# A change to a kernel

A Trainium2 kernel in raw Bass. Each change is traced through the code before it is run; then its result is given, and at the end why.

## The inputs

From the reference program:

~~~python
kernel_name = 'mk_adaln_d2_jaxref_r8_9ab8e8'
~~~

The reference program's inputs, by name, type and shape:

~~~text
L0_attn_x: float32 [2, 512, 512]
L0_attn_wq: float32 [512, 512]
L0_attn_wk: float32 [512, 128]
L0_attn_wv: float32 [512, 128]
L0_attn_wo: float32 [512, 512]
L0_ffn_A_w: float32 [512, 512]
L0_ffn_B_w: float32 [512, 512]
L0_ffn_Wq_w: float32 [16, 512]
L0_ffn_keys: float32 [64, 16]
L0_c: float32 [2, 512]
L0_wmod: float32 [512, 3072]
L1_attn_codes_attn: int32 [4, 512, 512]
L1_attn_scales_attn: float32 [4, 512, 8]
L1_attn_codes_gu: int32 [2, 1792, 512]
L1_attn_scales_gu: float32 [2, 1792, 8]
L1_attn_codes_down: int32 [512, 1792]
L1_attn_scales_down: float32 [512, 28]
L1_attn_lora_A_h: float32 [6, 16, 512]
L1_attn_lora_A_down: float32 [16, 1792]
L1_attn_lora_B_attn: float32 [4, 512, 16]
L1_attn_lora_B_gu: float32 [2, 1792, 16]
L1_attn_lora_B_down: float32 [512, 16]
L1_ffn_gate_q: int32 [1792, 512]
L1_ffn_gate_absmax: float32 [14336]
L1_ffn_up_q: int32 [1792, 512]
L1_ffn_up_absmax: float32 [14336]
L1_ffn_down_q: int32 [512, 1792]
L1_ffn_down_absmax: float32 [14336]
L1_c: float32 [2, 512]
L1_wmod: float32 [512, 3072]
~~~

## The kernel

This version passes the check below. Parts that the changes do not touch are left out, as marked.

~~~python
from contextlib import ExitStack
import numpy as np
import concourse.bass as bass
from concourse import mybir
F32 = mybir.dt.float32
F32R = mybir.dt.float32r
BF16 = mybir.dt.bfloat16
I32 = mybir.dt.int32
ALU = mybir.AluOpType
ACT = mybir.ActivationFunctionType
AX_X = mybir.AxisListType.X
P = 128
B, S, D = 2, 512, 512
T = B * S
NT = T // P
TB = S // P
KC = D // P
HEADS, GROUPS = 32, 8
HD = D // HEADS
REP = HEADS // GROUPS
KVW = GROUPS * HD
EXPERTS, RANK, TOPK = 64, 8, 16
ROUTER = 16
MLP = 1792
MC = MLP // P
LR = 16
EPS = 1e-5
MASKED = -1e30
COLS = [0, 1, 3, 4]
FIRST = [0, 1]
OTHER_ROWS = [(0, j) for j in range(2, 6)] + [(1, j) for j in range(6)]
RAMP = [
# ... lines 33 to 41 left out
PLANES = [7, 1, 2, 3, 4, 5, 6]
PW = 1024
LBW = 256
N_QKV, N_O = 6, 2
GU0, DN0 = 8, 22
GU1, DN1 = 29, 43
PIECES = 50
PIECES_AT = {2: (0, 1), 5: (2,), 7: (3,), 10: (4,), 12: (5,)}
STACKS = 3
RING = 3
AHEAD = 3
HEADS0_AT = [40, 44, 48, 52]
def ramp_at(n):
    if not 0 <= n < B * GROUPS * TB or n % 4 == 3:
        return None
    return divmod(n // 4 * 3 + n % 4, 8)
PROJECTIONS = [key for b in range(B) for key in [("q", b, h) for h in range(REP)] + [("vt", b), ("k", b), ("v", b)]]
def row_after(i):
    return OTHER_ROWS[i:i + 1]
def column_after(i):
    return [row for row in (row_after(i - 1) if i else []) if row[1] in COLS]
def job_list():
    jobs = []
    def mod(layer, js):
        for j in js:
            jobs.append((("modrow", layer, j), 0))
        for j in js:
            jobs.append((("modcol", layer, j), 0))
    def gates(name):
        for b in range(B):
            jobs.append(((name, b), 0))
    def norm(n):
        for b in range(B):
            for c in range(KC):
                jobs.append((("norm", n, b, c), 1))
# ... lines 77 to 125 left out
def build(nc, a, out):
    jobs = job_list()
    J = {key: n for n, (key, _) in enumerate(jobs)}
    CAST = {}
# ... lines 130 to 132 left out
    with ExitStack() as ctx:
        def sem(name):
            return ctx.enter_context(nc.semaphore(name))
# ... lines 136 to 138 left out
        def sb(name, shape, dt, where=None):
            size = int(np.prod(shape[1:])) * (2 if dt == BF16 else 4)
            if where is None:
                where = at[0]
                at[0] = (where + size + 31) // 32 * 32
            return nc.alloc_sbuf_tensor_at(name, shape, dt, offset=where)
        X = sb("X", [P, NT, D], F32)
        MR = sb("MR", [P, D], F32)
        gab0 = at[0]
        GAB = sb("GAB", [P, B, D], F32)
        MCOL = sb("MCOL", [P, 2, 4, KC, B], F32)
# ... lines 150 to 157 left out
        CT = sb("CT", [P, 2, KC, B], F32)
        ST6 = sb("ST6", [P, NT, 6], F32)
        MV = sb("MV", [P, NT, 2], F32)
        RS = sb("RS", [P, NT], F32)
        SD = sb("SD", [P, NT], F32)
        MX = sb("MX", [P, 2, REP], F32)
        MG = sb("MG", [P, 3, REP], F32)
        HH = sb("HH", [P, KC, T], F32R)
        HL = sb("HL", [P, KC, T], F32R)
        dec0 = at[0]
        CODE = sb("CODE", [P, 2, PW], I32)
        SCALE = sb("SCALE", [P, 2, PW], F32)
        PL = sb("PL", [P, 3, PW], F32)
        ACC = sb("ACC", [P, 2, PW], F32)
        wf0 = at[0]
        WF = sb("WF", [P, 2, PW + LBW], F32)
        R0 = at[0]
        K = 1024
        WM = sb("WM", [P, 3, KC, D], F32, dec0)
        WQKVF = sb("WQKVF", [P, KC, D + 2 * KVW], F32, dec0 + 24 * K)
        WQKVH = sb("WQKVH", [P, KC, D + 2 * KVW], F32R, R0 + 48 * K)
        WQKVL = sb("WQKVL", [P, KC, D + 2 * KVW], F32R, R0 + 60 * K)
        SCT = sb("SCT", [P, 2, KC, 32], F32, wf0)
        MRT = sb("MRT", [P, 2, D], F32, gab0)
        MRG = sb("MRG", [P, 4, D], F32, dec0 + 24 * K)
        GR = sb("GR", [P, D], F32, R0 + 72 * K)
        VT = sb("VT", [P, S], F32, R0 + 74 * K)
        FH = sb("FH", [P, KC, T], F32R, R0)
        FL = sb("FL", [P, KC, T], F32R, R0 + 16 * K)
        KH = sb("KH", [P, T], F32R, R0 + 32 * K)
        KL = sb("KL", [P, T], F32R, R0 + 36 * K)
        V = sb("V", [P, NT, GROUPS, 2, HD], F32, R0 + 40 * K)
        QS = sb("QS", [P, STACKS, REP, S], F32R, R0 + 76 * K)
        KS = sb("KS", [P, STACKS, S], F32R, dec0 + 40 * K)
        PT = sb("PT", [P, 2, TB, REP, P], F32, R0 + 48 * K)
        DG = sb("DG", [P, 2, REP, P], F32R, R0 + 64 * K)
        OT = sb("OT", [P, 2, S], F32, R0 + 68 * K)
        WT = [sb("WT0", [P, PW], F32, R0 + 72 * K), sb("WT1", [P, PW], F32, wf0)]
        NUM = sb("NUM", [P, KC, T], F32, dec0 - 32 * K)
        DEN = sb("DEN", [P, KC, T], F32, dec0 - 16 * K)
        WOF = sb("WOF", [P, KC, D], F32, dec0)
        ATF = sb("ATF", [P, KC, D], F32, dec0 + 8 * K)
        BTF = sb("BTF", [P, KC, D], F32, dec0 + 16 * K)
        WOH = sb("WOH", [P, KC, D], F32R, R0 + 48 * K)
        WOL = sb("WOL", [P, KC, D], F32R, R0 + 56 * K)
        ATH = sb("ATH", [P, KC, D], F32R, R0 + 64 * K)
        ATL = sb("ATL", [P, KC, D], F32R, R0 + 72 * K)
        BTH = sb("BTH", [P, KC, D], F32R, R0 + 80 * K)
        BTL = sb("BTL", [P, KC, D], F32R, R0 + 88 * K)
        RQF = sb("RQF", [P, KC, P], F32, wf0)
        RQH = sb("RQH", [P, KC, P], F32R, wf0 + 2 * K)
        RQL = sb("RQL", [P, KC, P], F32R, wf0 + 4 * K)
        KEYS = sb("KEYS", [ROUTER, EXPERTS], F32, wf0 + 6 * K)
        RQ = sb("RQ", [ROUTER, T], F32, R0)
        SCO = sb("SCO", [P, NT, EXPERTS], F32, R0 + 4 * K)
        SC1 = sb("SC1", [P, NT, EXPERTS], F32, R0 + 6 * K)
        SC2 = sb("SC2", [P, NT, EXPERTS], F32, R0 + 8 * K)
        EX = sb("EX", [P, NT, EXPERTS], F32, R0 + 10 * K)
        T8 = sb("T8", [P, NT, 2, 8], F32, R0 + 12 * K)
        NMX = sb("NMX", [P, NT], F32, R0 + 13 * K)
        SUM = sb("SUM", [P, NT], F32, R0 + 13 * K + 64)
        RSUM = sb("RSUM", [P, NT], F32, R0 + 13 * K + 128)
        GATE = sb("GATE", [P, NT, EXPERTS], F32, R0 + 96 * K)
        WSQ = sb("WSQ", [P, 2, PW], F32, R0 + 32 * K)
        WSO = sb("WSO", [P, 2, PW], F32, R0 + 56 * K)
        WQH = sb("WQH", [P, KC, D], F32R, R0 + 48 * K)
        WQL = sb("WQL", [P, KC, D], F32R, R0 + 56 * K)
        W2H = sb("W2H", [P, KC, D], F32R, R0 + 64 * K)
        W2L = sb("W2L", [P, KC, D], F32R, R0 + 72 * K)
        TL = sb("TL", [P, T], F32R, R0 + 86 * K)
        LF = sb("LF", [P, KC * P + D], F32, wf0)
        LQ = sb("LQ", [P, 2, KC * P + D], F32R, R0 + 32 * K)
        LOA = sb("LOA", [P, 2, KC * P], F32R, R0 + 80 * K)
        LOB = sb("LOB", [P, 2, D], F32R, R0 + 90 * K)
        LGA = sb("LGA", [P, 2, KC * P], F32R, R0 + 94 * K)
        X1T = sb("X1T", [P, S], F32, R0 + 44 * K)
        HID = sb("HID", [P, MC, T], F32, R0)
        WRH = sb("WRH", [P, RING, PW + LBW], F32R, R0 + 56 * K)
        WRL = sb("WRL", [P, RING, PW + LBW], F32R, R0 + 71 * K)
        SG = sb("SG", [P, 2, S], F32, R0 + 90 * K)
        TDH = sb("TDH", [P, T], F32R, R0 + 86 * K)
        TDL = sb("TDL", [P, T], F32R, R0 + 90 * K)
        LDBF = sb("LDBF", [P, D], F32, R0 + 96 * K)
        LDA = sb("LDA", [P, MC, 2 * LR], F32, R0 + 98 * K)
        LDBH = sb("LDBH", [P, D], F32R, R0 + 94 * K)
        LDBL = sb("LDBL", [P, D], F32R, R0 + 96 * K)
        assert R0 + 100 * K <= nc.sbuf_usable_end, (R0, nc.sbuf_usable_end)
        XN = [sb(f"XN{n}", [P, 4, D], F32, R0 + off * K) for n, off in enumerate((40, 40, 40, 0))]
        PS = ctx.enter_context(nc.psum_tensor("PS", [P, 8, 512], F32))
        def bank(key):
            return J[key] % 8
# ... lines 249 to 253 left out
        s_wqkv = sem("wqkv_loaded")
# ... lines 255 to 264 left out
        s_wqkvh = sem("wqkv_rounded")
        s_wqkvl = sem("wqkv_split")
# ... lines 267 to 288 left out
        s_ex = sem("router_exponentials_ready")
        s_code = [sem(f"codes_loaded_{i}") for i in range(2)]
        s_scale = [sem(f"scales_loaded_{i}") for i in range(2)]
        s_plane = sem("ramps_ready")
        s_used = sem("ramps_added")
        s_r0 = sem("first_ramps_ready")
        s_wf = sem("pieces_scaled")
        s_wh = sem("pieces_rounded")
        s_wl = sem("pieces_split")
        s_lora = [sem(f"lora_loaded_{i}") for i in range(3)]
        s_ldw = sem("lora_down_loaded")
        s_ph = sem("projection_weights_rounded")
        s_pl = sem("projection_weights_split")
        s_sg = sem("silu_ready")
        s_hsh = sem("hidden_rounded")
        s_hsl = sem("hidden_split")
# ... lines 305 to 314 left out
        class Chain:
            def __init__(self, eng, s):
                self.eng, self.s, self.n = eng, s, 0
            def __call__(self, ins):
                self.n += 1
                ins.then_inc(self.s, 1)
                self.eng.wait_ge(self.s, self.n)
        block = ctx.enter_context(nc.Block())
        GU_START = {0: GU0, 1: GU1}
        DN_START = {0: DN0, 1: DN1}
        HS_N = {0: 0, 1: MC}
        def slot(p):
            return (p - GU0) % RING
        def ring_no(p):
            return p - GU0 + 1
        def STC(n):
            return n * (TB * (TB + 1) // 2)
        def load_piece(sp, p):
            if p == 0:
                sp.wait_ge(s_mm, J["modrow", 1, 5] + 1)
            if p == N_QKV:
                sp.wait_ge(s_w0l, 1)
                sp.wait_ge(s_w0p, 3)
            if p >= 2:
                sp.wait_ge(s_plane, 7 * (p - 1))
                sp.wait_ge(s_r0, p - 1)
            sp.dma_start(CODE[:, p % 2], a["CODES"][p]).then_inc(s_code[p % 2], 16)
            if p >= 2:
                sp.wait_ge(s_wf, p - 1)
            for half in range(2):
                sp.dma_start(SCALE[64 * half:64 * half + 64, p % 2],
                             a["SCALES"][p, half:half + 1, :].to_broadcast([64, PW])).then_inc(s_scale[p % 2], 16)
# ... lines 347 to 352 left out
        def scale_loads(p):
            n = sum(2 + (GU0 <= q < DN0) for q in range(p % 2, p + 1, 2))
            return 16 * n
        def o_ramps(t):
            return [divmod(8 * N_QKV + 2 * t + i, 8) for i in range(2)]
        def projection_ramps(i):
            jobs_n = 2 * B * (KC + 1)
            first, last = (8 * AHEAD * x // jobs_n for x in (i, i + 1))
            return [divmod(8 * GU0 + step, 8) for step in range(first, last)]
# ... lines 362 to 377 left out
        def move_out(sp, n):
            b, g = divmod(n, GROUPS)
            sp.wait_ge(s_ot, n + 1)
            rows = slice(HD * g, HD * g + HD)
            cols = slice(b * S, b * S + S)
            for h in range(REP):
                sp.dma_start(NUM[rows, h, cols], OT[32 * h:32 * h + HD, n % 2]).then_inc(s_num[n % 2], 16)
                sp.dma_start(DEN[rows, h, cols], OT[32 * h + HD:32 * h + 32, n % 2]).then_inc(s_num[n % 2], 16)
        def copy_heads(act, n):
            act.wait_ge(s_pv, TB * (n + 1))
            if n >= 2:
                act.wait_ge(s_num[n % 2], 128 * (n // 2))
            nc.scalar.activation(OT[:, n % 2], PS[:, 7], ACT.Copy).then_inc(s_ot, 1)
        def weights_used(eng, p):
            for n in range(2):
                if GU_START[n] <= p < DN_START[n]:
                    eng.wait_ge(s_mm, J["gu", n, p - GU_START[n], B - 1, 1] + 1)
                elif DN_START[n] <= p < DN_START[n] + MC // 2:
                    hidden_used(eng, n, 2 * (p - DN_START[n]) + 1)
        def hidden_used(eng, n, k):
            if k < MC - 1:
                eng.wait_ge(s_hsu, (MC - 1) * n + k + 1)
            else:
                eng.wait_ge(s_mm, J["down", n, NT - 1] + 1)
        def tile_transposed(eng, u):
            g, ti = divmod(u, TB)
            if ti < TB - 1:
                eng.wait_ge(s_xnu, (TB - 1) * g + ti + 1)
            else:
                eng.wait_ge(s_mm, J["norm", g // B, g % B, KC - 1] + 1)
        def by_vector(n, k):
            return n == 1 and k % 2 == 1
        def hidden_is_split(eng, n, k):
            if by_vector(n, k):
                eng.wait_ge(s_hsv, k // 2 + 1)
            else:
                eng.wait_ge(s_hsl, MC * n + k + 1 if n == 0 else MC + k // 2 + 1)
        @block.sync
        def _(sp):
            sp.dma_start(CT[:], a["CT"]).then_inc(s_c, 16)
            for l in range(2):
                for j in range(6):
                    n = 6 * l + j
                    if n == len(FIRST):
                        sp.dma_start(WQKVF[:, :, 0:D], a["WQ"].rearrange("(c p) n -> p c n", p=P)).then_inc(s_wqkv, 16)
                    if n >= 3:
                        key = ("modrow", (n - 3) // 6, (n - 3) % 6)
                        sp.wait_ge(s_mm, J[key] + 1)
                    sp.dma_start(WM[:, n % 3], a[f"WM{l}"].rearrange("(c p) n -> p c n", p=P)[:, :, j * D:(j + 1) * D]
                                 ).then_inc(s_wm[n % 3], 16)
            for n in range(B * GROUPS + STACKS):
                if n >= STACKS:
                    move_out(sp, n - STACKS)
                if n < B * GROUPS:
                    load_stack(sp, n)
                for p in PIECES_AT.get(n, ()):
                    load_piece(sp, p)
                if n == B * GROUPS + STACKS - 2:
                    sp.wait_ge(s_wf, N_QKV)
                    sp.dma_start(WOF[:], a["WO"].rearrange("(c p) n -> p c n", p=P)).then_inc(s_wo, 16)
            for dst, name in ((ATF, "AT"), (BTF, "BT")):
                sp.dma_start(dst[:], a[name].rearrange("(c p) n -> p c n", p=P)).then_inc(s_l0w, 16)
            for p in range(N_QKV, PIECES):
                load_piece(sp, p)
            sp.wait_ge(s_out, 16 * NT)
        @block.gpsimd
        def _(pool):
# ... lines 445 to 453 left out
            def scale_piece(p):
                pool.wait_ge(s_used, 7 * (p + 1))
                pool.wait_ge(s_scale[p % 2], scale_loads(p))
                acc, sc = ACC[:, p % 2], SCALE[:, p % 2]
                if p < N_QKV:
                    dst = WT[p] if p < 2 else acc
                    if p < 2:
                        nc.gpsimd.tensor_tensor(dst[:], acc, sc, ALU.mult).then_inc(s_wf, 1)
                    else:
                        link(nc.gpsimd.tensor_tensor(acc, acc, sc, ALU.mult))
                elif p < GU0:
                    if p == N_QKV:
                        pool.wait_ge(s_mm, J["wo", NT - 1] + 1)
                    nc.gpsimd.tensor_tensor(WSO[:, p - N_QKV], acc, sc, ALU.mult).then_inc(s_wf, 1)
                else:
                    if p < GU0 + 2:
                        pool.wait_ge(s_pl, 5)
                    else:
                        pool.wait_ge(s_wl, ring_no(p) - 2)
                    nc.gpsimd.tensor_tensor(WF[:, p % 2, 0:PW], acc, sc, ALU.mult).then_inc(s_wf, 1)
            def add_piece(p):
                if p < 2:
                    return
                pool.wait_ge(s_wf, p)
                if p >= 4:
                    for i in range(STACKS):
                        pool.wait_ge(s_qks[i], 128 * len(range(i, B * GROUPS, STACKS)))
                dst = WT[p % 2][:] if p < 4 else WSQ[:, p % 2]
                nc.gpsimd.tensor_tensor(dst, WT[p % 2][:], ACC[:, p % 2], ALU.add).then_inc(s_wf, 1)
# ... lines 483 to 505 left out
            for i, (dst, raw, high) in enumerate(((RQL, RQF, RQH), (ATL, ATF, ATH), (BTL, BTF, BTH))):
                pool.wait_ge(s_w0h, i + 2)
                nc.gpsimd.tensor_tensor(dst[:], raw[:], high[:], ALU.subtract).then_inc(s_w0p, 1)
            for p in range(N_QKV, GU0):
                scale_piece(p)
            pool.wait_ge(s_ph, 1)
            nc.gpsimd.tensor_tensor(W2L[:].rearrange("p c n -> p (c n)"), WSO[:].rearrange("p a n -> p (a n)"),
                                    W2H[:].rearrange("p c n -> p (c n)"), ALU.subtract).then_inc(s_pl, 1)
            pool.wait_ge(s_ph, 2)
            pool.wait_ge(s_pl, 1)
            nc.gpsimd.tensor_tensor(WQL[:].rearrange("p c n -> p (c n)"), WSQ[:].rearrange("p a n -> p (a n)"),
                                    WQH[:].rearrange("p c n -> p (c n)"), ALU.subtract).then_inc(s_pl, 1)
            def split_piece(p):
                w = PW + (LBW if GU0 <= p < DN0 else 0)
                pool.wait_ge(s_wh, ring_no(p))
                nc.gpsimd.tensor_tensor(WRL[:, slot(p), 0:w], WF[:, p % 2, 0:w], WRH[:, slot(p), 0:w], ALU.subtract
                                        ).then_inc(s_wl, 1)
            def step(p):
                if p < PIECES:
                    scale_piece(p)
                if GU0 <= p - 1 < PIECES:
                    split_piece(p - 1)
            def hidden_split(n, k):
                i = HS_N[n] + k
                pool.wait_ge(s_hsh, i + 1)
                nc.gpsimd.tensor_tensor(HL[:, k % 4], HID[:, k], HH[:, k % 4], ALU.subtract).then_inc(s_hsl, 1)
            for p in range(GU0, GU0 + AHEAD):
                step(p)
            for n in range(2):
                for m in range(MC):
                    step(GU_START[n] + m + AHEAD)
                for k in range(2):
                    if not by_vector(n, k):
                        hidden_split(n, k)
                for i in range(MC // 2):
                    for k in (2 * i + 2, 2 * i + 3):
                        if k < MC and not by_vector(n, k):
                            hidden_split(n, k)
                    step(DN_START[n] + i + AHEAD)
        @block.scalar
        def _(act):
# ... lines 547 to 550 left out
            for dst, name in ((negid, "NEGID"), (identB, "IDENTB"), (maskB, "MASKB"), (sel, "SEL"), (sumsel, "SUMSEL")):
                act.dma_start(dst[:], a[name]).then_inc(s_const, 16)
            act.dma_start(WQKVF[:, :, D:D + KVW], a["WK"].rearrange("(c p) n -> p c n", p=P)).then_inc(s_wqkv, 16)
            act.dma_start(WQKVF[:, :, D + KVW:], a["WV"].rearrange("(c p) n -> p c n", p=P)).then_inc(s_wqkv, 16)
            act.wait_ge(s_c, 16)
            act.wait_ge(s_sct, 1)
            nc.scalar.activation(SCT[:, :, :, 0:B], CT[:], ACT.Silu).then_inc(s_silu, 1)
            act.wait_ge(s_ident, 16)
            nc.scalar.activation(identR[:], ident[:], ACT.Copy).then_inc(s_silu, 1)
            nc.scalar.activation(onesR[:], ident[:], ACT.Identity, scale=0.0, bias=1.0).then_inc(s_silu, 1)
            act.wait_ge(s_wqkv, 48)
            nc.scalar.activation(WQKVH[:], WQKVF[:], ACT.Copy).then_inc(s_wqkvh, 1)
            def deviations(n, b):
                act.wait_ge(s_var, 2 * n + b + 1)
                tiles = slice(b * TB, (b + 1) * TB)
                nc.scalar.activation(SD[:, tiles], MV[:, tiles, 1], ACT.Sqrt, bias=EPS).then_inc(s_sd, 1)
            def norm_round(n, b):
                layer, v = divmod(n, 2)
                for c in range(KC):
                    if (b, c) == (0, 0):
                        act.wait_ge(s_mc, n + 1)
                    act.wait_ge(s_mm, J["norm", n, b, c] + 1)
                    for dst, done in ((HH[:, c, b * S:(b + 1) * S], s_cast), (XN[n][:, 2 + c % 2], s_whole)):
                        if done is s_whole:
                            act.wait_ge(s_free, J["norm", n, b, c] - 1)
                        nc.scalar.activation(dst, PS[:, bank(("norm", n, b, c))], ACT.Identity,
                                             scale=MCOL[:, layer, 2 * v + 1, c, b:b + 1],
                                             bias=MCOL[:, layer, 2 * v, c, b:b + 1]).then_inc(done, 1)
            def norm(n):
                for b in range(B):
                    deviations(n, b)
                    norm_round(n, b)
            norm(0)
            for b in range(B):
                cols = slice(b * S, (b + 1) * S)
                for h in range(REP):
                    act.wait_ge(s_mm, J["q", b, h] + 1)
                    nc.scalar.activation(FH[:, h, cols], PS[:, bank(("q", b, h))], ACT.Copy).then_inc(s_cast, 1)
                act.wait_ge(s_mm, J["k", b] + 1)
                nc.scalar.activation(KH[:, cols], PS[:, bank(("k", b))], ACT.Copy).then_inc(s_cast, 1)
            def plane(p, i):
                n = 7 * p + i
                if i == 0:
                    act.wait_ge(s_code[p % 2], 16 * (p // 2 + 1))
                if n >= 3:
                    act.wait_ge(s_used, n - 2)
                r = PLANES[i]
                nc.scalar.activation(PL[:, n % 3], CODE[:, p % 2], ACT.Relu, scale=RAMP[r][0], bias=RAMP[r][1]
                                     ).then_inc(s_plane, 1)
            def planes(p):
                for i in range(7):
                    plane(p, i)
            def round_heads(b, h):
                act.wait_ge(s_div, b * REP + h + 1)
                nc.scalar.activation(FH[:, h, b * S:(b + 1) * S], NUM[:, h, b * S:(b + 1) * S], ACT.Copy
                                     ).then_inc(s_oh, 1)
# ... lines 607 to 639 left out
            nc.scalar.activation(ATH[:], ATF[:], ACT.Copy).then_inc(s_w0h, 1)
            nc.scalar.activation(BTH[:], BTF[:], ACT.Copy).then_inc(s_w0h, 1)
            norm(1)
            for t in range(NT):
                act.wait_ge(s_nmx, t + 1)
                nc.scalar.activation(EX[:, t], SCO[:, t], ACT.Exp, bias=NMX[:, t:t + 1]).then_inc(s_ex, 1)
            def round_piece(p):
                w = PW + (LBW if GU0 <= p < DN0 else 0)
                act.wait_ge(s_wf, p + 1)
                if GU0 <= p < DN0:
                    act.wait_ge(s_scale[p % 2], scale_loads(p))
                if p < GU0 + RING:
                    if p == GU0:
                        act.wait_ge(s_mm, J["o", B - 1, KC - 1] + 1)
                else:
                    weights_used(act, p - RING)
                nc.scalar.activation(WRH[:, slot(p), 0:w], WF[:, p % 2, 0:w], ACT.Copy).then_inc(s_wh, 1)
            for t in range(NT):
                act.wait_ge(s_mm, J["zt", t] + 1)
                nc.scalar.activation(FH[:, :, t * P:(t + 1) * P],
                                     PS[:, bank(("zt", t))].rearrange("p (c k) -> p c k", c=KC), ACT.Copy
                                     ).then_inc(s_cast, 1)
                for p, i in o_ramps(t):
                    if i > 0:
                        plane(p, i - 1)
            act.wait_ge(s_mm, J["z", NT - 1] + 1)
            act.wait_ge(s_wf, GU0)
            nc.scalar.activation(W2H[:].rearrange("p c n -> p (c n)"), WSO[:].rearrange("p a n -> p (a n)"),
                                 ACT.Copy).then_inc(s_ph, 1)
            nc.scalar.activation(WQH[:].rearrange("p c n -> p (c n)"), WSQ[:].rearrange("p a n -> p (a n)"),
                                 ACT.Copy).then_inc(s_ph, 1)
            act.dma_start(LF[:], a["LQKV"]).then_inc(s_lora[0], 16)
            norm(2)
            act.wait_ge(s_pl, 2)
            act.wait_ge(s_lora[0], 16)
            nc.scalar.activation(LQ[:, 0], LF[:], ACT.Copy).then_inc(s_ph, 1)
            act.wait_ge(s_pl, 3)
            act.dma_start(LF[:], a["LO"]).then_inc(s_lora[1], 16)
            act.wait_ge(s_lora[1], 16)
            nc.scalar.activation(LOA[:, 0], LF[:, 0:KC * P], ACT.Copy).then_inc(ch_act, 1)
            nc.scalar.activation(LOB[:, 0], LF[:, KC * P:], ACT.Copy).then_inc(s_ph, 1)
            act.wait_ge(s_pl, 4)
            act.dma_start(LF[:, 0:KC * P], a["LGA"]).then_inc(s_lora[2], 16)
            act.wait_ge(s_lora[2], 16)
            nc.scalar.activation(LGA[:, 0], LF[:, 0:KC * P], ACT.Copy).then_inc(s_ph, 1)
            def round_inner(key):
                act.wait_ge(s_mm, J[key] + 1)
                nc.scalar.activation(TL[:, key[1] * S:(key[1] + 1) * S], PS[:, bank(key)], ACT.Copy).then_inc(s_cast, 1)
            def ride(i):
                for p, step in projection_ramps(i):
                    if step > 0:
                        plane(p, step - 1)
# ... lines 692 to 708 left out
            def step(p):
                if GU0 + AHEAD <= p < PIECES:
                    planes(p)
                if GU0 <= p - 1 < PIECES:
                    round_piece(p - 1)
            def round_hidden(n, k):
                i = HS_N[n] + k
                if k < 4:
                    act.wait_ge(s_mm, J["gu", n, MC - 1, B - 1, 1] + 1)
                    if n == 0:
                        act.wait_ge(s_x1u, k + 1)
                else:
                    hidden_used(act, n, k - 4)
                act.wait_ge(s_free, J["gu", n, k, B - 1, 1] + 1)
                nc.scalar.activation(HH[:, k % 4], HID[:, k], ACT.Copy).then_inc(s_hsh, 1)
# ... lines 724 to 760 left out
        def _(dve):
            link = Chain(dve, ch_dve)
            def mod_row(l, j):
                dst = MRT[:, COLS.index(j) % 2] if j in COLS else MRG[:, 2 * l + j // 3]
                dve.wait_ge(s_mm, J["modrow", l, j] + 1)
                if j in COLS and (l, j) not in ((0, 0), (0, 1)):
                    before = 4 * l + COLS.index(j) - 2
                    dve.wait_ge(s_mm, J["modcol", before // 4, COLS[before % 4]] + 1)
                nc.vector.tensor_copy(dst, PS[:, bank(("modrow", l, j))]).then_inc(s_free, 1)
            def mod_column(l, j):
                v = COLS.index(j)
                dve.wait_ge(s_mm, J["modcol", l, j] + 1)
                nc.vector.reduce_sum(MCOL[:, l, v],
                                     PS[:, bank(("modcol", l, j))].rearrange("p (c k m) -> p c m k", k=KC, m=32)
                                     [:, :, 0:B, :], AX_X).then_inc(s_free, 1)
                if v % 2:
                    dve.wait_ge(s_free, J["modcol", l, j] + 1)
                    nc.vector.tensor_scalar(MCOL[:, l, v], MCOL[:, l, v], 1.0, None, ALU.add).then_inc(s_mc, 1)
            def gate_values():
                dve.wait_ge(s_free, J["gsum",] + 1)
                link(nc.vector.tensor_scalar(MR[:], GR[:], 0.0, 2.0, ALU.is_ge, ALU.mult))
                link(nc.vector.scalar_tensor_tensor(GR[:], GR[:], -1.0, GR[:], ALU.mult, ALU.max))
                link(nc.vector.tensor_scalar(GR[:], GR[:], 0.25, None, ALU.max))
                nc.vector.scalar_tensor_tensor(MR[:], MR[:], -1.0, GR[:], ALU.add, ALU.mult).then_inc(s_mr, 1)
            def stats(t):
                link(nc.vector.bn_stats(ST6[:, t], X[:, t]))
                ins = nc.vector.bn_aggr(MV[:, t], ST6[:, t])
                if t % TB == TB - 1:
                    ins.then_inc(s_var, 1)
                else:
                    link(ins)
            def normalise(n, b):
                dve.wait_ge(s_sd, B * n + b + 1)
                link(nc.vector.reciprocal(RS[:, b * TB:(b + 1) * TB], SD[:, b * TB:(b + 1) * TB]))
                for ti in range(TB):
                    t = b * TB + ti
                    u = (B * n + b) * TB + ti
                    if u % (B * TB) >= 2:
                        tile_transposed(dve, u - 2)
                    nc.vector.tensor_scalar(XN[n][:, u % 2], X[:, t], MV[:, t, 0:1], RS[:, t:t + 1],
                                            ALU.subtract, ALU.mult).then_inc(s_xn, 1)
            def modulate(n, b):
                for c in range(KC):
                    key = ("norm", n, b, c)
                    cols = slice(b * S, (b + 1) * S)
                    dve.wait_ge(s_cast, CAST[key])
                    dve.wait_ge(s_whole, (B * n + b) * KC + c + 1)
                    nc.vector.tensor_tensor(HL[:, c, cols], XN[n][:, 2 + c % 2], HH[:, c, cols], ALU.subtract
                                            ).then_inc(s_free, 1)
            def rest(dst, key, high, scale=None, rows=slice(0, P)):
                dve.wait_ge(s_mm, J[key] + 1)
                dve.wait_ge(s_cast, CAST[key])
                src = PS[rows, bank(key)]
                if scale is None:
                    ins = nc.vector.tensor_tensor(dst, src, high, ALU.subtract)
                else:
                    ins = nc.vector.scalar_tensor_tensor(dst, src, scale, high, ALU.mult, ALU.subtract)
                ins.then_inc(s_free, 1)
            def gates(name):
                for b in range(B):
                    dve.wait_ge(s_mm, J[name, b] + 1)
                    nc.vector.tensor_copy(GAB[:, b], PS[:, bank((name, b))]).then_inc(s_free, 1)
                dve.wait_ge(s_free, J[name, B - 1] + 1)
            def residual(key, t):
                dve.wait_ge(s_mm, J[key] + 1)
                link(nc.vector.tensor_tensor(PS[:, bank(key)], PS[:, bank(key)], GAB[:, t // TB], ALU.mult))
                nc.vector.tensor_tensor(X[:, t], X[:, t], PS[:, bank(key)], ALU.add).then_inc(s_free, 1)
                dve.wait_ge(s_free, J[key] + 1)
            def ramp(p, i):
                acc = ACC[:, p % 2]
                if i == 0:
                    dve.wait_ge(s_code[p % 2], 16 * (p // 2 + 1))
                    if p >= 2:
                        dve.wait_ge(s_wf, p - 1)
                    nc.vector.tensor_scalar(acc, CODE[:, p % 2], RAMP[0][0], RAMP[0][1], ALU.mult, ALU.add
                                            ).then_inc(s_r0, 1)
                    return
                n, r = 7 * p + i - 1, PLANES[i - 1]
                dve.wait_ge(s_plane, n + 1)
                if i == 1:
                    dve.wait_ge(s_r0, p + 1)
                    ins = nc.vector.scalar_tensor_tensor(acc, acc, RAMP[0][2], PL[:, n % 3], ALU.min, ALU.add)
                else:
                    dve.wait_ge(s_used, n)
                    ins = nc.vector.scalar_tensor_tensor(acc, PL[:, n % 3], RAMP[r][2], acc, ALU.min, ALU.add)
                ins.then_inc(s_used, 1)
            def hidden_split(n, k):
                dve.wait_ge(s_hsh, HS_N[n] + k + 1)
                nc.vector.tensor_tensor(HL[:, k % 4], HID[:, k], HH[:, k % 4], ALU.subtract).then_inc(s_hsv, 1)
            def decode(p):
                for i in range(8):
                    ramp(p, i)
            def divide(b, h):
                cols = slice(b * S, (b + 1) * S)
                for i in range(2):
                    dve.wait_ge(s_num[i], 512 * (b + 1))
                link(nc.vector.reciprocal(DEN[:, h, cols], DEN[:, h, cols]))
                nc.vector.tensor_tensor(NUM[:, h, cols], NUM[:, h, cols], DEN[:, h, cols], ALU.mult).then_inc(s_div, 1)
            def split_heads(b, h):
                cols = slice(b * S, (b + 1) * S)
                dve.wait_ge(s_oh, b * REP + h + 1)
                nc.vector.tensor_tensor(FL[:, h, cols], NUM[:, h, cols], FH[:, h, cols], ALU.subtract).then_inc(s_oL, 1)
            for b in range(B):
                dve.wait_ge(s_x[b], 16)
                for ti in range(TB):
                    stats(b * TB + ti)
                if b == 0:
                    for j in FIRST:
                        mod_row(0, j)
                    for j in FIRST:
                        mod_column(0, j)
                normalise(0, b)
                modulate(0, b)
                if b == 0:
                    dve.wait_ge(s_wqkvh, 1)
                    nc.vector.tensor_tensor(WQKVL[:], WQKVF[:], WQKVH[:], ALU.subtract).then_inc(s_wqkvl, 1)
            for i, key in enumerate(PROJECTIONS):
                b = key[1]
                cols = slice(b * S, (b + 1) * S)
                if key[0] == "q":
                    rest(FL[:, key[2], cols], key, FH[:, key[2], cols])
                elif key[0] == "k":
# ... lines 883 to 918 left out
            dve.wait_ge(s_w0h, 1)
            nc.vector.tensor_tensor(WOL[:], WOF[:], WOH[:], ALU.subtract).then_inc(s_w0l, 1)
            for h in range(REP):
                divide(1, h)
# ... lines 923 to 925 left out
            gates("ga0")
            for b in range(B):
                for ti in range(TB):
                    t = b * TB + ti
                    residual(("wo", t), t)
                    stats(t)
                if b:
                    modulate(1, b - 1)
                normalise(1, b)
            modulate(1, B - 1)
            for b in range(B):
                dve.wait_ge(s_mm, J["rq", b] + 1)
                nc.vector.tensor_copy(RQ[:, b * S:(b + 1) * S], PS[0:ROUTER, bank(("rq", b))]).then_inc(s_free, 1)
            for b in range(B):
                dve.wait_ge(s_mm, J["score", b] + 1)
                nc.vector.tensor_copy(SCO[:, b * TB:(b + 1) * TB].rearrange("p t e -> p (t e)"),
                                      PS[:, bank(("score", b)), 0:TB * EXPERTS]).then_inc(s_free, 1)
            dve.wait_ge(s_free, J["score", B - 1] + 1)
            for t in range(NT):
                link(nc.vector.max(T8[:, t, 0], SCO[:, t]))
                nc.vector.tensor_scalar(NMX[:, t:t + 1], T8[:, t, 0, 0:1], -1.0, None, ALU.mult).then_inc(s_nmx, 1)
                link(nc.vector.match_replace(SC1[:, t], T8[:, t, 0], SCO[:, t], -3e38))
                link(nc.vector.max(T8[:, t, 1], SC1[:, t]))
# ... lines 949 to 957 left out
            for i in range(NT + 2):
# ... lines 959 to 966 left out
                if 1 <= i <= NT:
# ... lines 968 to 971 left out
                    nc.vector.tensor_tensor(FL[:, :, cols], PS[:, bank(("zt", t))].rearrange("p (c k) -> p c k", c=KC),
                                            FH[:, :, cols], ALU.subtract).then_inc(s_free, 1)
                if i >= 2:
                    t = i - 2
                    residual(("y", t), t)
                    stats(t)
                if 1 <= i <= NT:
                    for p, step in o_ramps(i - 1):
                        ramp(p, step)
            for b in range(B):
                normalise(2, b)
                modulate(2, b)
            dve.wait_ge(s_ph, 3)
            nc.vector.tensor_tensor(LQ[:, 1], LF[:], LQ[:, 0], ALU.subtract).then_inc(s_pl, 1)
            dve.wait_ge(s_ph, 4)
            dve.wait_ge(ch_act, 1)
            link(nc.vector.tensor_tensor(LOA[:, 1], LF[:, 0:KC * P], LOA[:, 0], ALU.subtract))
            nc.vector.tensor_tensor(LOB[:, 1], LF[:, KC * P:], LOB[:, 0], ALU.subtract).then_inc(s_pl, 1)
            dve.wait_ge(s_ph, 5)
            nc.vector.tensor_tensor(LGA[:, 1], LF[:, 0:KC * P], LGA[:, 0], ALU.subtract).then_inc(s_pl, 1)
            def inner(key):
                cols = slice(key[1] * S, (key[1] + 1) * S)
                rest(TL[64:P, cols], key, TL[64:P, cols], rows=slice(64, P))
            def ride(i):
                for p, step in projection_ramps(i):
                    ramp(p, step)
# ... lines 998 to 1004 left out
            for b in range(B):
                inner(("to", b))
                ride((B + b) * (KC + 1))
                for m in range(KC):
                    key, cols = ("o", b, m), slice(b * S, (b + 1) * S)
                    dve.wait_ge(s_mm, J[key] + 1)
                    link(nc.vector.tensor_tensor(X1T[:], PS[:, bank(key)], HH[:, m, cols], ALU.add))
                    nc.vector.tensor_tensor(X1T[:], X1T[:], HL[:, m, cols], ALU.add).then_inc(s_x1, 1)
                    dve.wait_ge(s_cast, CAST[key])
                    nc.vector.tensor_tensor(HL[:, m, cols], X1T[:], HH[:, m, cols], ALU.subtract).then_inc(s_free, 1)
                    dve.wait_ge(s_free, J[key] + 1)
                    ride((B + b) * (KC + 1) + m + 1)
            for b in range(B):
                inner(("tgu", b))
            for n in range(2):
                for m in range(MC):
                    decode(GU_START[n] + m + AHEAD)
                    for b in range(B):
# ... lines 1023 to 1025 left out
                        nc.vector.tensor_tensor(HID[:, m, b * S:(b + 1) * S], SG[:, i % 2],
                                                PS[:, bank(("gu", n, m, b, 1))], ALU.mult).then_inc(s_free, 2)
                if n == 0:
                    dve.wait_ge(s_ldh, 1)
                    nc.vector.tensor_tensor(LDBL[:], LDBF[:], LDBH[:], ALU.subtract).then_inc(s_ldl, 1)
                    for b in range(B):
                        cols = slice(b * S, (b + 1) * S)
                        rest(TDL[:, cols], ("td", b), TDH[:, cols])
                gates(f"g{n}")
                if n == 1:
                    hidden_split(n, 1)
                for i in range(MC // 2):
                    if DN_START[n] + i + AHEAD < PIECES:
                        decode(DN_START[n] + i + AHEAD)
                    if n == 1 and 2 * i + 3 < MC:
                        hidden_split(n, 2 * i + 3)
                for b in range(B):
                    for ti in range(TB):
                        t = b * TB + ti
                        residual(("down", n, t), t)
                        if n == 0:
                            stats(t)
                    if n == 0:
                        if b:
                            modulate(3, b - 1)
                        normalise(3, b)
                if n == 0:
                    modulate(3, B - 1)
        @block.tensor
        def _(pe):
            def begin(key):
                if J[key] >= 8:
                    pe.wait_ge(s_free, J[key] - 7)
                return PS[:, bank(key)]
            def product(dst, left, right, start=True, stop=True):
                pairs = [(left(k), right(k)) for k in range(KC)]
                for k, ((lh, ll), (rh, rl)) in enumerate(pairs):
                    nc.tensor.matmul(dst, lh, rh, start=start and k == 0, stop=False)
                    nc.tensor.matmul(dst, ll, rh, start=False, stop=False)
                    ins = nc.tensor.matmul(dst, lh, rl, start=False, stop=stop and k == KC - 1)
                return ins
            def h_cols(cols):
                return lambda k: (HH[:, k, cols], HL[:, k, cols])
            def f_cols(cols):
                return lambda k: (FH[:, k, cols], FL[:, k, cols])
            def pair(hi, lo, cols):
                return lambda k: (hi[:, k, cols], lo[:, k, cols])
            def mod_row(l, j):
                n = 6 * l + j
                if n == 0:
                    pe.wait_ge(s_silu, 1)
                dst = begin(("modrow", l, j))
                pe.wait_ge(s_wm[n % 3], 16 * (n // 3 + 1))
                for k in range(KC):
                    q = 32 * k
                    ins = nc.tensor.matmul(dst[q:q + 32], SCT[:, l, k], WM[:, n % 3, k], start=True, stop=True,
                                           tile_position=(0, q))
                ins.then_inc(s_mm, 1)
            def mod_column(l, j):
                dst = begin(("modcol", l, j))
                pe.wait_ge(s_free, J["modrow", l, j] + 1)
                for c in range(KC):
                    ins = nc.tensor.transpose(dst[:, c * P:(c + 1) * P],
                                              MRT[:, COLS.index(j) % 2, c * P:(c + 1) * P], ident[:])
                ins.then_inc(s_mm, 1)
            def norm(n):
                for b in range(B):
                    dst = [begin(("norm", n, b, c)) for c in range(KC)]
                    for ti in range(TB):
                        u = (B * n + b) * TB + ti
                        pe.wait_ge(s_xn, u + 1)
                        for c in range(KC):
                            ins = nc.tensor.transpose(dst[c][:, ti * P:(ti + 1) * P],
                                                      XN[n][:, u % 2, c * P:(c + 1) * P], ident[:])
                            if ti == TB - 1:
                                ins.then_inc(s_mm, 1)
                        if ti < TB - 1:
                            ins.then_inc(s_xnu, 1)
            def gates(name, l, w):
                pe.wait_ge(s_mr, 1)
                for b in range(B):
                    dst = begin((name, b))
                    q = 64 * l + 32 * w
                    nc.tensor.matmul(dst, sel[q:q + B, b], MR[q:q + B], start=True, stop=True).then_inc(s_mm, 1)
# ... lines 1110 to 1239 left out
            def inner(key, weights):
                cols = slice(key[1] * S, (key[1] + 1) * S)
                product(begin(key), lambda k: tuple(weights[:, i, k * P:(k + 1) * P] for i in range(2)),
                        (f_cols if key[0] == "to" else h_cols)(cols)).then_inc(s_mm, 1)
            def outer(dst, weights, b):
                nc.tensor.matmul(dst, weights[0], TL[:, b * S:(b + 1) * S], start=False, stop=False)
                return nc.tensor.matmul(dst, weights[1], TL[:, b * S:(b + 1) * S], start=False, stop=True)
# ... lines 1247 to 1277 left out
                            def w(k):
                                off = (mat * KC + k) * P
                                return WRH[:, slot(p), off:off + P], WRL[:, slot(p), off:off + P]
# ... lines 1281 to 1336 left out
    def f(name):
        return np.asarray(x[name])
    def pad_cols(m, copies, width):
        out = np.zeros((m.shape[0], P), m.dtype)
        for off in copies:
            out[:, off:off + m.shape[1]] = m
        return out.reshape(-1, P, P).transpose(1, 0, 2)
    def pad_rows(m, copies):
        out = np.zeros((P, m.shape[1]), m.dtype)
        for off in copies:
            out[off:off + m.shape[0]] = m
        return out
# ... lines 1349 to 1358 left out
    def attn(codes):
        return codes.reshape(D, 2, 2, P).transpose(1, 3, 2, 0).reshape(2, P, PW)
    def attn_s(s):
        return s.reshape(D, 2, 2, 2).transpose(1, 3, 2, 0).reshape(2, 2, PW)
    def gu(g, u):
        return np.stack([g, u]).reshape(2, MC, P, KC, P).transpose(1, 4, 0, 3, 2).reshape(MC, P, PW)
    def gu_s(g, u):
        return np.stack([g, u]).reshape(2, MC, P, KC, 2).transpose(1, 4, 0, 3, 2).reshape(MC, 2, PW)
    def down(w):
        return w.reshape(D, MC // 2, 2, P).transpose(1, 3, 2, 0).reshape(MC // 2, P, PW)
    def down_s(s):
        return s.reshape(D, MC // 2, 2, 2).transpose(1, 3, 2, 0).reshape(MC // 2, 2, PW)
# ... lines 1371 to 1411 left out
def kernel(**inputs):
    import concourse.bacc as bacc
    from concourse.bass_utils import run_bass_kernel_spmd
    nc = bacc.Bacc("TRN2", target_bir_lowering=False, num_devices=1)
    arrays = layout(inputs)
    a = {k: nc.dram_tensor(f"in_{k}", v.shape, mybir.dt.from_np(v.dtype), kind="ExternalInput").ap()
         for k, v in arrays.items()}
    out = nc.dram_tensor("out_x", (T, D), F32, kind="ExternalOutput").ap()
    build(nc, a, out)
    r = run_bass_kernel_spmd(nc, [{f"in_{k}": v for k, v in arrays.items()}], core_ids=[0])
    return r.results[0]["out_x"].reshape(B, S, D)
~~~

## The check

Each version is built for the chip and then run in the instruction-level simulator with its race detector on. The run must end, and the outputs must be finite and agree with the reference within bounds. A version can fail by a data race, a semaphore race, a deadlock, NaN or inf, wrong values, a read of memory that it has not written, or a refusal by the build. The simulator fills memory that was never written with NaN and refuses most reads of bytes that still belong to an earlier tile. The race detector takes semaphore waits and drains, with what follows from them, as order. Queue order serves between TensorE's matmuls and transposes, except in the row-tile case below; on another engine it does not order a compute instruction's write after an earlier compute instruction's read, whatever the distance. It also counts as data races, when nothing orders them, two engines on one PSUM bank and 32-partition quadrant, reads included; two matmuls from different row tiles of one tiling mode into one bank and quadrant; and two Pool instructions in which different Q7 cores both read or both write the same 16 partitions, the cores being counted from each operand's start partition. A wait on an engine's compute instruction covers its earlier compute instructions. Most reads of SBUF or PSUM bytes last written under another tensor's name are refused, padding included.

## Change 1, to the kernel above

~~~diff
--- before.py
+++ after.py
@@ -405,8 +405,10 @@
                 eng.wait_ge(s_xnu, (TB - 1) * g + ti + 1)
             else:
                 eng.wait_ge(s_mm, J["norm", g // B, g % B, KC - 1] + 1)
+        def ramp_by_gpsimd(p):
+            return GU1 + AHEAD <= p < DN1 + AHEAD
         def by_vector(n, k):
-            return n == 1 and k % 2 == 1
+            return n == 1 and k % 2 == 0
         def hidden_is_split(eng, n, k):
             if by_vector(n, k):
                 eng.wait_ge(s_hsv, k // 2 + 1)
@@ -520,7 +522,15 @@
                 pool.wait_ge(s_wh, ring_no(p))
                 nc.gpsimd.tensor_tensor(WRL[:, slot(p), 0:w], WF[:, p % 2, 0:w], WRH[:, slot(p), 0:w], ALU.subtract
                                         ).then_inc(s_wl, 1)
+            def first_ramp(p):
+                if p >= 2:
+                    pool.wait_ge(s_wf, p - 1)
+                pool.wait_ge(s_code[p % 2], 16 * (p // 2 + 1))
+                nc.gpsimd.tensor_scalar(ACC[:, p % 2], CODE[:, p % 2], RAMP[0][0], RAMP[0][1], ALU.mult, ALU.add
+                                        ).then_inc(s_r0, 1)
             def step(p):
+                if ramp_by_gpsimd(p + 1):
+                    first_ramp(p + 1)
                 if p < PIECES:
                     scale_piece(p)
                 if GU0 <= p - 1 < PIECES:
@@ -532,11 +542,13 @@
             for p in range(GU0, GU0 + AHEAD):
                 step(p)
             for n in range(2):
-                for m in range(MC):
+                for m in range(MC - 1):
                     step(GU_START[n] + m + AHEAD)
                 for k in range(2):
                     if not by_vector(n, k):
                         hidden_split(n, k)
+                    if k == 0:
+                        step(DN_START[n] - 1 + AHEAD)
                 for i in range(MC // 2):
                     for k in (2 * i + 2, 2 * i + 3):
                         if k < MC and not by_vector(n, k):
@@ -558,8 +570,6 @@
             act.wait_ge(s_ident, 16)
             nc.scalar.activation(identR[:], ident[:], ACT.Copy).then_inc(s_silu, 1)
             nc.scalar.activation(onesR[:], ident[:], ACT.Identity, scale=0.0, bias=1.0).then_inc(s_silu, 1)
-            act.wait_ge(s_wqkv, 48)
-            nc.scalar.activation(WQKVH[:], WQKVF[:], ACT.Copy).then_inc(s_wqkvh, 1)
             def deviations(n, b):
                 act.wait_ge(s_var, 2 * n + b + 1)
                 tiles = slice(b * TB, (b + 1) * TB)
@@ -579,8 +589,14 @@
             def norm(n):
                 for b in range(B):
                     deviations(n, b)
+                for b in range(B):
                     norm_round(n, b)
-            norm(0)
+            for b in range(B):
+                deviations(0, b)
+            norm_round(0, 0)
+            act.wait_ge(s_wqkv, 48)
+            nc.scalar.activation(WQKVH[:], WQKVF[:], ACT.Copy).then_inc(s_wqkvh, 1)
+            norm_round(0, 1)
             for b in range(B):
                 cols = slice(b * S, (b + 1) * S)
                 for h in range(REP):
@@ -662,6 +678,9 @@
                 for p, i in o_ramps(t):
                     if i > 0:
                         plane(p, i - 1)
+                if t == NT - 2:
+                    deviations(2, 0)
+            deviations(2, 1)
             act.wait_ge(s_mm, J["z", NT - 1] + 1)
             act.wait_ge(s_wf, GU0)
             nc.scalar.activation(W2H[:].rearrange("p c n -> p (c n)"), WSO[:].rearrange("p a n -> p (a n)"),
@@ -669,7 +688,8 @@
             nc.scalar.activation(WQH[:].rearrange("p c n -> p (c n)"), WSQ[:].rearrange("p a n -> p (a n)"),
                                  ACT.Copy).then_inc(s_ph, 1)
             act.dma_start(LF[:], a["LQKV"]).then_inc(s_lora[0], 16)
-            norm(2)
+            for b in range(B):
+                norm_round(2, b)
             act.wait_ge(s_pl, 2)
             act.wait_ge(s_lora[0], 16)
             nc.scalar.activation(LQ[:, 0], LF[:], ACT.Copy).then_inc(s_ph, 1)
@@ -829,6 +849,8 @@
             def ramp(p, i):
                 acc = ACC[:, p % 2]
                 if i == 0:
+                    if ramp_by_gpsimd(p):
+                        return
                     dve.wait_ge(s_code[p % 2], 16 * (p // 2 + 1))
                     if p >= 2:
                         dve.wait_ge(s_wf, p - 1)
@@ -870,10 +892,10 @@
                     for j in FIRST:
                         mod_column(0, j)
                 normalise(0, b)
-                modulate(0, b)
-                if b == 0:
-                    dve.wait_ge(s_wqkvh, 1)
-                    nc.vector.tensor_tensor(WQKVL[:], WQKVF[:], WQKVH[:], ALU.subtract).then_inc(s_wqkvl, 1)
+            modulate(0, 0)
+            dve.wait_ge(s_wqkvh, 1)
+            nc.vector.tensor_tensor(WQKVL[:], WQKVF[:], WQKVH[:], ALU.subtract).then_inc(s_wqkvl, 1)
+            modulate(0, 1)
             for i, key in enumerate(PROJECTIONS):
                 b = key[1]
                 cols = slice(b * S, (b + 1) * S)
@@ -929,10 +951,9 @@
                     t = b * TB + ti
                     residual(("wo", t), t)
                     stats(t)
-                if b:
-                    modulate(1, b - 1)
                 normalise(1, b)
-            modulate(1, B - 1)
+            for b in range(B):
+                modulate(1, b)
             for b in range(B):
                 dve.wait_ge(s_mm, J["rq", b] + 1)
                 nc.vector.tensor_copy(RQ[:, b * S:(b + 1) * S], PS[0:ROUTER, bank(("rq", b))]).then_inc(s_free, 1)
@@ -980,6 +1001,7 @@
                         ramp(p, step)
             for b in range(B):
                 normalise(2, b)
+            for b in range(B):
                 modulate(2, b)
             dve.wait_ge(s_ph, 3)
             nc.vector.tensor_tensor(LQ[:, 1], LF[:], LQ[:, 0], ALU.subtract).then_inc(s_pl, 1)
@@ -1033,12 +1055,12 @@
                         rest(TDL[:, cols], ("td", b), TDH[:, cols])
                 gates(f"g{n}")
                 if n == 1:
-                    hidden_split(n, 1)
+                    hidden_split(n, 0)
                 for i in range(MC // 2):
                     if DN_START[n] + i + AHEAD < PIECES:
                         decode(DN_START[n] + i + AHEAD)
-                    if n == 1 and 2 * i + 3 < MC:
-                        hidden_split(n, 2 * i + 3)
+                    if n == 1 and 2 * i + 2 < MC:
+                        hidden_split(n, 2 * i + 2)
                 for b in range(B):
                     for ti in range(TB):
                         t = b * TB + ti
@@ -1046,11 +1068,10 @@
                         if n == 0:
                             stats(t)
                     if n == 0:
-                        if b:
-                            modulate(3, b - 1)
                         normalise(3, b)
                 if n == 0:
-                    modulate(3, B - 1)
+                    for b in range(B):
+                        modulate(3, b)
         @block.tensor
         def _(pe):
             def begin(key):
~~~

### Trace

1. Hunks in order.
 - `ramp_by_gpsimd(p)` is added: `GU1 + AHEAD <= p < DN1 + AHEAD`, so 32 <= p < 46. `by_vector` flips to even k for n = 1 (HL, s_hsv, s_hsl).
 - Pool gets `first_ramp(p)`: reads CODE, writes ACC, increments s_r0. `step(p)` calls `first_ramp(p + 1)`.
 - Pool's gate/up loop stops one step early; that step moves between hidden splits 0 and 1.
 - ACT: WQKVH rounding moves between `norm_round(0, 0)` and `norm_round(0, 1)`; `norm(n)` does both deviations first; those of norm 2 move into and after the zt loop (SD, s_sd).
 - DVE: `ramp(p, 0)` returns early for 32..45; every `modulate` moves after both `normalise` calls; WQKVL sits between the two of norm 0; hidden splits become even k.

2. Norm 0: can the new order lock? ACT `deviations(0, 1)` waits s_var >= 2, from DVE stats of b = 1, which follow `normalise(0, 0)`. That needs s_sd >= 1, given by `deviations(0, 0)`, and PE transposes, which need the first mod jobs only. PE `begin(("norm", 0, 1, c))` waits `s_free >= J - 7`, i.e. jobs up to eight earlier. The norm's own eight jobs are contiguous in the printed `norm`, so the furthest needed is the job just before norm 0. No modulate is required. ACT `norm_round(0, 0)` for c = 2 needs s_free of c = 0, given by `modulate(0, 0)`, which DVE reaches after `normalise(0, 1)`. Then DVE waits s_wqkvh, issued right after `norm_round(0, 0)`. No cycle. WQKVL ends up at R0+60K..72K and XN0 at R0+40K..48K, so they are disjoint.

3. Norms 1 and 3: `normalise(1, 0)` already preceded the b = 1 residuals; only `modulate(1, 0)` moves later. `tile_transposed` for u = 12 and beyond needs PE transposes of b = 0 and b = 1, whose banks wait on jobs before the norm (`wo`, then `down`); those are released by `residual` before `normalise(n, 1)`. XN slots 2 and 3 are reused under `act.wait_ge(s_free, J["norm", n, b, c] - 1)`, which is the modulate two jobs back. job_list is partly left out; nothing printed contradicts this.

4. Norm 2: does `deviations(2, 0)` at t = 6 wait on something that waits for ACT? It needs s_var >= 5, from `stats(3)` at DVE i = 5, whose zt and planes were served by ACT at t <= 4. `deviations(2, 1)` needs `stats(7)` at i = 9, after zt 7 and its planes. DVE can now write XN2 (R0+40K..48K) before the WQH rounding; WSQ ends at R0+40K and WQH starts at R0+48K, so nothing printed there is hit. HH is still written after the z wait on ACT. This place holds.

5. Hidden halves. For n = 1 odd k on Pool, s_hsl goes MC + 1, MC + 2, ... and `MC + k // 2 + 1` gives 15 for k = 1 and 21 for k = 13. Even k on DVE gives s_hsv 1..7. Counts match. For n = 0 Pool does split 0 before `step(24)`. Split 0 needs ACT `round_hidden(0, 0)`, after the last gate/up product, whose piece 21 is split in `step(22)`. On Pool, `decode(24)` itself waits only s_wf >= 23. For n = 1, `step(45)` comes before split 1; it needs s_used >= 322, from `decode(45)` at m = 13. ACT's HH slot for k = 4 waits on k = 0 used, split by DVE before `decode(46)`. No cycle appears.

6. `first_ramp` coverage and operands. `step(31)` gives p = 32 and `step(44)` gives p = 45, fourteen pieces, matching the fourteen skipped by DVE. The operation is SBUF to SBUF on 128 partitions, so Pool's ban on PSUM is not touched. The write of ACC[:, p % 2] follows `pool.wait_ge(s_wf, p - 1)`, the completed scale of p - 2, itself after the DVE ramps of p - 2 by s_used. CODE of p is not reloaded until `s_r0 >= p + 1` and the planes are done. The Trainium skill's GPSIMD page warns that Pool instructions are no barrier between cores; here the same partitions belong to the same core, and the wait is present too.

7. Who increments s_r0 now? DVE for p = 0..31 and 46..49, Pool for 32..45. The waits are `dve.wait_ge(s_r0, p + 1)` at i = 1 and `sp.wait_ge(s_r0, p - 1)` in load_piece. Is each increment ordered after the preceding one at the two handovers?
 - Handover 45 to 46: DVE waits s_r0 >= 46 in `ramp(45, 1)` before it issues `ramp(46, 0)`. Ordered.
 - Inside 32..45, both increments come from Pool, with s_wf waits. `first_ramp(33)` waits s_wf >= 32, the scale of 31, which waited s_used >= 224, hence all ramps of 31.
 - Handover 31 to 32 is taken next.

8. The calls at 31 to 32. DVE ends n = 0 with `decode(30)` at i = 5 and `decode(31)` at i = 6. Pool does `step(30)` then `step(31)`, with no hidden split between (k = 14, 15 are skipped). `step(31)` starts with `first_ramp(32)`, before `scale_piece(31)`. Its waits are s_wf >= 31 (Pool's own scale of 30, after s_used >= 217, the end of decode 30) and s_code[0] >= 16 * 17 = 272.

 Could the codes of 32 imply `ramp(31, 0)` is done? `load_piece(32)` issues CODE after `s_plane >= 217` and `s_r0 >= 31`, both satisfied by piece 30. The scale loads of 31 before it wait s_wf >= 30. Pool's `split_piece(29)` waits s_wh >= 22, from ACT `round_piece(29)`, which follows planes of 30. None of these passes through `ramp(31, 0)`.

9. The consequence. With s_r0 at 31, two unordered increments are pending: DVE's from `ramp(31, 0)` and Pool's from `first_ramp(32)`. DVE `ramp(31, 1)` waits s_r0 >= 32, and either one can meet it. If Pool's arrives first, that wait releases while `ramp(31, 0)` may still be writing ACC[:, 1], which `ramp(31, 1)` reads and rewrites. `load_piece(33)` has the same `s_r0 >= 32` guarding CODE[:, 1], though s_plane does not cover DVE's own read. In likely timing DVE is earlier, since Pool must first scale piece 30, but that is timing, not a wait.

10. Weighing. The norm reorderings, WQKVH move, hidden-split parity and Pool order close on printed waits. The shared s_r0 at the value 32 does not: the lack of order holds on every schedule, and it strikes before any wrong value would. An ACC data race is a possible consequence of the same hole, but the ambiguous wait is the root. Forecast: the race detector reports a semaphore race on s_r0.

Verdict before the run: it fails with a semaphore race (chance of passing: 8 in 100).

### Result

The version failed with a semaphore race.

~~~text
SemaphoreRace: Pool (I-1661) increments semaphore 153:first_ramps_ready from 32 to 33 and is not ordered after DVE (I-5685)'s wait for it >= 32, which can be met by DVE (I-5682) (incremented it to 32) and also by this update: on hardware the wait may pass after either.
~~~

## Trying a fix

Steps 8 and 9 found it: Pool I-1661 is `first_ramp(32)`, DVE I-5682 is `ramp(31, 0)` and I-5685 `ramp(31, 1)`. The repair tried here orders Pool's 33rd increment after DVE's 32nd; `first_ramp` is where the handover happens, and the handover 45 to 46 is already ordered.

~~~diff
--- before.py
+++ after.py
@@ -524,4 +524,5 @@
                                         ).then_inc(s_wl, 1)
             def first_ramp(p):
+                pool.wait_ge(s_r0, p)
                 if p >= 2:
                     pool.wait_ge(s_wf, p - 1)
~~~

With `pool.wait_ge(s_r0, p)`, the increment for 32 follows all 32 DVE increments, so waits for 32 on DVE and in `load_piece(33)` have one meaning. For 33 to 45 the wait counts Pool's own increments. A lock is unlikely: `ramp(31, 0)` needs the scale of 29 and the codes of 31, and `scale_piece(31)` waits on that decode anyway. The remaining risk is a second fault in the reordered norms or the left-out lines. Chance of passing: 84 in 100.

The patched version passed the check.

The pass confirms that the new wait orders the two writers of `s_r0` in the simulator's check; the patched version was not run on a chip. The patch cures the fault and keeps every part of the change. It gives up only Pool's freedom to issue `first_ramp(32)` before `ramp(31, 0)` has finished; for 33 to 45 it waits on Pool's own previous first ramp.

## Why change 1 failed

For a wait for at least a count, an uncounted increment is safe when it is ordered after the wait or after the increments that the wait counted; in `ramp(31, 1)` neither holds, and the wait can pass on the wrong one. This is how the semaphore check in use reads a count. Before the change DVE alone incremented `s_r0`, and it waited on each first ramp in `ramp(p, 1)` before it issued the next.

A chip could be harmed (not run): an early release leaves `ramp(31, 1)` reading `ACC` straight after its writer, and the Trainium skill's VectorE page measures stale reads between some pairs of consecutive DVE instructions without a semaphore.

The trace in hindsight. The forecast was right. Step 8 decided it: the two waits of `first_ramp(32)`, traced back, never pass through `ramp(31, 0)`. Recounted: 217, 224, 272, 322, and 15 and 21 for `s_hsl` all hold. One remark in step 9 is false: `s_plane` does cover DVE's own read of `CODE[:, 1]`, because `load_piece(33)` waits for 224 there, which needs `plane(31, 6)`; that waits `s_used` >= 221, an increment by `ramp(31, 4)`, which DVE reaches only after `ramp(31, 0)`. Steps 2 and 3 leaned on `job_list`, and step 8 on `load_piece`, both partly left out, so step 10 says too much where it closes the norm reorderings on printed waits. The patched version keeps the norm moves, the even hidden splits and the Pool reordering, which settles those for the check only.

To carry over. When part of a counted series of increments moves to another engine, take each wait that the new writer's first increment could meet, and trace that increment back to the wait or to the increments that the wait counts; if it is ordered after neither, make the new writer wait for the old writer's last count, or give each writer its own semaphore.
